# A change to a kernel

A Trainium2 kernel in raw Bass. Each change is traced through the code before it is run; then its result is given, and at the end why.

## The inputs

From the reference program:

~~~python
kernel_name = 'mk_flamingo_gated_d1_seqx_r4_7a1491'
~~~

The reference program's inputs, by name, type and shape:

~~~text
x: float32 [16, 112, 256]
ctx_1024: float32 [16, 375, 256]
mask_Bx1xSxS2_if1: int32 [16, 1, 112, 375]
g_xattn: float32 [1]
g_ffn: float32 [1]
L0_xattn_Wq: float32 [256, 256]
L0_xattn_bq: float32 [256]
L0_xattn_Wo: float32 [256, 256]
L0_xattn_bo: float32 [256]
L0_ffn_rhs: float32 [256, 256]
~~~

## The kernel

This version passes the check below. Parts that the changes do not touch are left out, as marked.

~~~python
from contextlib import ExitStack
from concourse import mybir
F32 = mybir.dt.float32
BF16 = mybir.dt.bfloat16
I32 = mybir.dt.int32
ALU = mybir.AluOpType
ACT = mybir.ActivationFunctionType
AX_X = mybir.AxisListType.X
MASKED = -(2.0 ** 100)
ROUND = 1.5 * 2.0 ** 23
INT8_MAX = 127.0
LN_EPS = 1e-5
# ... lines 13 to 15 left out
HI, MID, LO = 0, 1, 2
Q_PARTS = (HI, HI, HI, MID, MID, LO)
K_PARTS = (HI, MID, LO, HI, MID, HI)
def flamingo_gated_block(nc, x, ctx_t, mask, g_xattn, g_ffn, wq_t, bq, wo_t, bo, rhs_t, out):
    NB, S, D = x.shape
    KEYS = mask.shape[2]
    P = 128
    DC = D // P
    H = 16
    DK = D // H
    HH = H // 2
    KPAD = 384
    KC = KPAD // P
    CHUNK = [min(P, KEYS - c * P) for c in range(KC)]
    G = 4
    NG = H // G
    UNITS = NG * KC
# ... lines 33 to 38 stand in the diff
    GROUPS = ((0, 1), (1, MB)) + tuple((b, b + MB) for b in range(MB, NB, MB))
    with ExitStack() as stack_:
        def sb(name, shape, dt=F32):
# ... lines 42 to 44 left out
        def sem(name):
            return stack_.enter_context(nc.semaphore(name))
        ident = sb("ident", [P, P])
        ident_bf = sb("ident_bf", [P, P], BF16)
        ones = sb("ones", [P, P])
        one_pairs = sb("one_pairs", [P, P])
        ones_bf = sb("ones_bf", [P, 1], BF16)
        wq_sb = sb("wq_sb", [P, DC, D])
# ... lines 53 to 57 left out
        tanh_g = sb("tanh_g", [S, 2])
# ... lines 59 to 66 left out
        scale_row = sb("scale_row", [S, D])
# ... lines 68 to 77 left out
        stats1 = sb("stats1", [S, 6])
# ... lines 79 to 99 left out
        o_t = sb("o_t", [P, NG * S])
        inv_sum = sb("inv_sum", [S, H])
        attn = sb("attn", [S, D])
# ... lines 103 to 108 left out
        centred = sb("centred", [S, D])
# ... lines 110 to 114 left out
        q_low = sb("q_low", [S, D])
        q_round = sb("q_round", [S, D])
        q_int_t = sb("q_int_t", [P, DC, S], BF16)
        ffn = sb("ffn", [S, D])
        final = sb("final", [S, 2, 2, D])
        rows_ps = [bank(f"rows_ps{i}") for i in range(NR)]
# ... lines 121 to 126 stand in the diff
        s_warm = sem("ones_matrix_ready")
        s_gates = sem("gates_loaded")
        s_ident = sem("ident_ready")
        s_const = sem("constants_ready")
        s_ones = [sem(f"ones_rows{i}_written") for i in range(NB4)]
# ... lines 132 to 134 left out
        s_tanh = sem("tanh_ready")
# ... lines 136 to 147 left out
        s_stats1 = sem("stats1_ready")
# ... lines 149 to 155 left out
        s_max = sem("row_max_ready")
# ... lines 157 to 159 left out
        s_pv = sem("pv_done")
        s_o = sem("o_t_copied")
        s_stats2 = sem("stats2_ready")
        s_rstd2 = sem("rstd2_ready")
        s_amax = sem("amax_ready")
# ... lines 165 to 170 stand in the diff
        JOBS = {
            1: [("v0", 2)], 2: [("m1", 0), ("v1", 2)], 3: [("ot", -1)], 4: [("k0", 3)], 5: [("q8", -2)],
# ... lines 173 to 185 stand in the diff
        def jobs_at(t, u):
# ... lines 187 to 197 stand in the diff
        KINDS = sorted({k for k, _ in order})
        s_job = {k: sem(f"job_{k}_ready") for k in KINDS}
        s_read = {k: sem(f"job_{k}_read") for k in KINDS}
        job_at = {job: i for i, job in enumerate(order)}
        def job_bank(kind, b):
            return job_ps[job_at[(kind, b)] % NJ]
        def has(b):
            return 0 <= b < NB
# ... lines 206 to 214 left out
        def _(sp):
            def load_x(j):
                if j >= 2:
                    sp.wait_ge(s_y, 2 * (j - 1))
                    sp.wait_ge(s_xbo, 2 * (j - 1))
                sp.dma_start(x_sb[:, j % 2, :, :], x[2 * j:2 * j + 2].rearrange("b s d -> s b d")
                             ).then_inc(s_x[j % 2], 16)
            def load_ctx(b):
                if b >= NC:
                    sp.wait_ge(s_job["k1"], b - NC + 1)
                sp.dma_start(ctx_sb[:, b % NC, :, :], ctx_t[b]).then_inc(s_ctx[b % NC], 16)
            def load_masks(i):
                bs = slice(*GROUPS[i])
                sp.dma_start(mask_sb[:, bs, :], mask[bs].rearrange("b s k -> s b k")).then_inc(s_mask[i], 16)
            def fill_stack(b, parts, src, dst, landed, part):
                if b >= NB4:
                    sp.wait_ge(s_st, UNITS * (b - NB4 + 1))
# ... lines 232 to 236 left out
            def fill_k(b, part):
                sp.wait_ge((s_khi, s_kmid, s_klo)[part], DC * (b + 1))
                fill_stack(b, K_PARTS, k_part, k_stack, s_kst, part)
            def fill_q(b, part):
                sp.wait_ge((s_qhi, s_qmid, s_qlo)[part], b + 1)
                fill_stack(b, Q_PARTS, q_part, q_stack, s_qst, part)
            def max_rows(b, a):
                sp.wait_ge(s_read[f"m{a}"], b + 1)
                if b >= NB4:
                    sp.wait_ge(s_st, UNITS * (b - NB4 + 1))
                sp.dma_start(q_stack[TERMS:STACK, b % NB4, :, a, :], m_t[:, a, :]).then_inc(s_mrow[a][b % 2], 16)
            load_x(0)
            sp.dma_start(wq_sb[:], wq_t).then_inc(s_wq, 16)
            load_ctx(0)
            sp.dma_start(bq_sb[:], bq).then_inc(s_bq, 16)
            load_ctx(1)
# ... lines 253 to 255 left out
            load_masks(0)
            sp.dma_start(rhs_sb[:], rhs_t).then_inc(s_rhs_w, 16)
            load_masks(1)
# ... lines 259 to 285 stand in the diff
                b = t - 2
                if NB - 2 <= b < NB:
                    sp.wait_ge(s_final, b + 1)
                    sp.dma_start(out[b], final[:, b // 2 % 2, b % 2, :]).then_inc(s_out[b // 2 % 2], 16)
                elif has(b) and b % 2 == 1:
# ... lines 291 to 293 left out
            stores = [16 * len(range(i, NB // 2, 2)) for i in range(2)]
            stores[(NB // 2 - 1) % 2] += 16
# ... lines 296 to 298 left out
        def _(pe):
            def bank_free(kind, b):
                i = job_at[(kind, b)]
                if i >= NJ:
                    k, bb = order[i - NJ]
                    pe.wait_ge(s_read[k], bb + 1)
            def mm(out_, lhs_t, rhs, start=True, stop=True):
                return nc.tensor.matmul(out_, lhs_t, rhs, start=start, stop=stop, skip_group_check=True)
# ... lines 307 to 312 left out
            def v_transpose(b, c):
                pe.wait_ge(s_read["k1"], b + 1)
# ... lines 315 to 318 left out
            def y_transpose(b):
                pe.wait_ge(s_y, b + 1)
                for c in range(DC):
                    ins = nc.tensor.transpose(job_bank("xt", b)[:, c * S:(c + 1) * S],
                                              y_sb[:, c * P:(c + 1) * P], ident[0:S, 0:S])
                return ins
            def q_projection(b):
                pe.wait_ge(s_read["xt"], b + 1)
                for a in range(DC):
                    for c in range(DC):
                        ins = mm(job_bank("qp", b)[:, a * S:(a + 1) * S], wq_sb[:, c, a * P:(a + 1) * P],
                                 y_t[:, c, :], c == 0, c == DC - 1)
                return ins
            def max_transpose(b, a):
                pe.wait_ge(s_mpart, 2 * b + a + 1)
                return nc.tensor.transpose(job_bank(f"m{a}", b)[0:3 * HH, 0:S // 2].bitcast(BF16),
                                           m_part[:, a, :, :].rearrange("q n h -> q (n h)"),
# ... lines 336 to 345 stand in the diff
                    ins = nc.tensor.transpose(job_bank("nt", b)[:, c * S:(c + 1) * S],
                                              attn[:, c * P:(c + 1) * P], ident[0:S, 0:S])
                return ins
            def out_projection(b):
                pe.wait_ge(s_wo, 16)
                pe.wait_ge(s_read["nt"], b + 1)
                for c in range(DC):
                    ins = mm(job_bank("wo", b)[0:S, 0:D], attn_t[:, c, :], wo_sb[:, c, :], c == 0, c == DC - 1)
                return ins
            def q_int_transpose(b):
                pe.wait_ge(s_qround, b + 1)
                for c in range(DC):
                    ins = nc.tensor.transpose(
                        job_bank("q8", b)[:, c * S:(c + 1) * S],
# ... lines 360 to 365 stand in the diff
                return ins
            run = {
                "k0": lambda b: k_projection(b, 0), "k1": lambda b: k_projection(b, 1),
                "v0": lambda b: v_transpose(b, 0), "v1": lambda b: v_transpose(b, 1),
                "v2": lambda b: v_transpose(b, 2), "xt": y_transpose, "qp": q_projection,
                "m0": lambda b: max_transpose(b, 0), "m1": lambda b: max_transpose(b, 1),
                "ot": o_transpose, "nt": attn_transpose, "wo": out_projection,
                "q8": q_int_transpose, "ff": ffn_product,
            }
            def row_scores(b, h):
# ... lines 376 to 378 left out
                r = H * b + h
                if r >= NR:
                    pe.wait_ge(s_max, r - NR + 1)
                mm(rows_ps[r % NR][0:S, 0:KEYS], q_stack[0:TERMS, b % NB4, h % HH, h // HH, :],
                   k_stack[0:TERMS, b % NB4, h % HH, h // HH, 0:KEYS]).then_inc(s_rows, 1)
            def scores_t(n, masked):
# ... lines 385 to 394 left out
                if masked:
                    mm(tile[:, 0:G * S].rearrange("k (j q) -> k j q", j=G), penalty[:, b, c * P:(c + 1) * P],
                       ident_bf[0:S, 0:S].unsqueeze(1).to_broadcast([S, G, S]), True, False)
                for j in range(G):
                    h = G * g + j
                    ins = mm(tile[:, j * S:(j + 1) * S],
                             k_stack[0:STACK, b % NB4, h % HH, h // HH, c * P:(c + 1) * P],
                             q_stack[0:STACK, b % NB4, h % HH, h // HH, :], not masked, not masked or j == G - 1)
                ins.then_inc(s_st, 1)
            def pv(n):
                b, g, c = n // UNITS, n % UNITS // KC, n % KC
                if n % UNITS == 0:
                    pe.wait_ge(s_read["v2"], b + 1)
# ... lines 408 to 415 stand in the diff
            def rhs_transpose(_):
                pe.wait_ge(s_rhs, 1)
                for c in range(DC):
                    for a in range(DC):
                        ins = nc.tensor.transpose(
                            job_bank("rt", 0)[:, (c * D + a * P) // 2:(c * D + (a + 1) * P) // 2].bitcast(BF16),
                            rhs_qt[:, a, c * P:(c + 1) * P], ident_bf[:, :])
                return ins
            def scale_broadcast(_):
                pe.wait_ge(s_diag, 1)
                for a in range(DC):
                    ins = mm(job_bank("sc", 0)[0:S, a * P:(a + 1) * P], ones[:, 0:S], scale_diag[:, a, :])
                return ins
            def sum_penalties(i):
                pe.wait_ge(s_pen, penalties_for(MB * i + 1))
                for b in range(MB * i, MB * (i + 1)):
                    ins = mm(job_bank(f"f{i}", 0)[0:1, 0:KEYS], ones_bf[0:S, 0:1], penalty[:, b, 0:KEYS],
                             b == MB * i, b == MB * (i + 1) - 1)
                return ins
# ... lines 435 to 440 stand in the diff
                    if has(t + 1):
                        for h in heads_in(t, u):
                            row_scores(t + 1, h)
                    if 0 <= n + 1 < UNITS * NB:
                        scores_t(n + 1, masked)
# ... lines 446 to 452 stand in the diff
            for _ in range(WARM_UP):
                mm(st_ps[0][:, 0:P], ones[:, :], ones[:, :])
# ... lines 455 to 457 left out
            for t in PERIODS:
# ... lines 459 to 462 left out
            with pe.If(unmasked):
                for t in PERIODS:
# ... lines 465 to 471 left out
        def _(act):
            step = [0]
            def settle(ins):
                step[0] += 1
                ins.then_inc(s_act, 1)
                act.wait_ge(s_act, step[0])
            def exp(n):
                b, c = n // UNITS, n % KC
                act.wait_ge(s_st, n + 1)
                if n >= NP_:
                    act.wait_ge(s_pv, n - NP_ + 1)
                nc.scalar.activation(p_t[0:CHUNK[c], n % NP_, :], st_ps[n % NT][0:CHUNK[c], 0:G * S],
                                     ACT.Exp).then_inc(s_p, 1)
            def k_copy(b, a):
                act.wait_ge(s_job[f"k{a}"], b + 1)
                if a == 0 and b >= 2:
                    act.wait_ge(s_job["v2"], b - 1)
                    act.wait_ge(s_krest, DC * (b - 1))
                nc.scalar.activation(k32[:, b % 2, a, :], job_bank(f"k{a}", b)[:, 0:KEYS], ACT.Identity,
                                     bias=bq_sb[:, a:a + 1]).then_inc(s_read[f"k{a}"], 1)
            def k_high(b, a):
                if a == 0 and b >= 2:
                    stacked(act, s_kst, b - 2, len(K_PARTS))
                act.wait_ge(s_read[f"k{a}"], b + 1)
                nc.scalar.copy(k_part[:, b % 2, HI, a, 0:KEYS], k32[:, b % 2, a, :]).then_inc(s_khi, 1)
            def v_copy(b, c):
                act.wait_ge(s_job[f"v{c}"], b + 1)
                if b == 0 and c == 0:
                    act.wait_ge(s_const, 3)
                if c == 0 and b >= 4:
                    act.wait_ge(s_pv, UNITS * (b - 3))
                n = CHUNK[c]
                nc.scalar.copy(
                    v_ones[0:n, b % 4, c, :, 0:DK].rearrange("k (a h) d -> k a h d", a=DC),
                    job_bank(f"v{c}", b)[0:n, 0:D].rearrange("k (a d h) -> k a h d", a=DC, d=DK),
                ).then_inc(s_read[f"v{c}"], 1)
            def y_copy(b):
                act.wait_ge(s_job["xt"], b + 1)
                if b >= 1:
                    act.wait_ge(s_job["qp"], b)
                nc.scalar.copy(y_t[:, :, :].rearrange("p c q -> p (c q)"),
                               job_bank("xt", b)[:, 0:DC * S]).then_inc(s_read["xt"], 1)
            def q_copy(b):
                act.wait_ge(s_job["qp"], b + 1)
                if b >= 1:
                    act.wait_ge(s_qrest, b)
                for a in range(DC):
                    ins = nc.scalar.activation(q32[:, a, :], job_bank("qp", b)[:, a * S:(a + 1) * S],
                                               ACT.Identity, bias=bq_scaled[:, a:a + 1], scale=DK ** -0.5)
                ins.then_inc(s_read["qp"], 1)
                act.wait_ge(s_read["qp"], b + 1)
                if b >= 2:
                    stacked(act, s_qst, b - 2, len(Q_PARTS))
                nc.scalar.copy(q_part[:, b % 2, HI, :, :], q32[:, :, :]).then_inc(s_qhi, 1)
            def max_copy(b, a):
                act.wait_ge(s_job[f"m{a}"], b + 1)
                if b >= 1:
                    act.wait_ge(s_mrow[a][(b - 1) % 2], 16 * ((b - 1) // 2 + 1))
# ... lines 530 to 539 stand in the diff
                    act.wait_ge(s_job["wo"], b)
                nc.scalar.copy(attn_t[:, :, :].rearrange("p c q -> p (c q)"),
                               job_bank("nt", b)[:, 0:DC * S]).then_inc(s_read["nt"], 1)
            def q_int_copy(b):
                act.wait_ge(s_job["q8"], b + 1)
                if b >= 1:
                    act.wait_ge(s_job["ff"], b)
                nc.scalar.activation(q_int_t[:, :, :].rearrange("p c q -> p (c q)"), job_bank("q8", b)[:, 0:DC * S],
                                     ACT.Copy, bias=-ROUND).then_inc(s_read["q8"], 1)
            def ones_rows(j, half):
                n = HH // 2
                rows = k_stack[TERMS:STACK, j, n * half:n * (half + 1), :, :].rearrange("p h a n -> p (h a n)")
                pairs = rows.bitcast(F32).rearrange("p (r n) -> p r n", n=P)
                nc.scalar.copy(pairs, one_pairs[TERMS:STACK, :].unsqueeze(1).to_broadcast([3, n * DC * KPAD // 2 // P, P])
                               ).then_inc(s_ones[j], 1)
            act.wait_ge(s_pairs, 1)
            for half in range(2):
                ones_rows(1, half)
            act.wait_ge(s_bq, 16)
            nc.scalar.mul(bq_scaled[:, :], bq_sb[:, :], DK ** -0.5).then_inc(s_bias, 1)
            act.wait_ge(s_bias, 1)
            def gate():
                act.wait_ge(s_gates, 16 * 3)
                nc.scalar.activation(tanh_g[:, :], gates[:, :], ACT.Tanh).then_inc(s_tanh, 1)
                act.wait_ge(s_tanh, 1)
                nc.scalar.activation(bo_row[:, :], bo_row[:, :], ACT.Copy, scale=tanh_g[:, 0:1]).then_inc(s_bo, 1)
            def fill_first_q(part):
                act.wait_ge((s_qhi, s_qmid, s_qlo)[part], 1)
                for i in [i for i, p in enumerate(Q_PARTS) if p == part]:
                    act.dma_start(
# ... lines 570 to 613 stand in the diff
                        max_copy(t, 1)
                    if u == 3 and has(t + 2):
                        v_copy(t + 2, 1)
                    if u == 5 and has(t + 3):
                        k_copy(t + 3, 0)
                    if t == NB and u == 4:
                        attn_copy(t - 1)
                    if u == 6 and has(t - 2):
# ... lines 622 to 631 stand in the diff
                        y_copy(t + 3)
                    if u == 11 and has(t + 3):
                        k_copy(t + 3, 1)
                        k_high(t + 3, 1)
        @block.vector
        def _(dve):
            step = [0]
            def settle(ins):
                step[0] += 1
                ins.then_inc(s_dve, 1)
                dve.wait_ge(s_dve, step[0])
            def max_of_row(b, h):
                r = H * b + h
# ... lines 645 to 649 left out
                nc.vector.tensor_tensor_reduce(
                    out=masked_scores[:, r % NR, :], in0=rows_ps[r % NR][0:S, 0:KEYS],
                    in1=penalty[:, b, 0:KEYS], scale=1.0, scalar=LOWEST, op0=ALU.add, op1=ALU.max,
                    accum_out=row_max[:, b % 2, h:h + 1]).then_inc(s_max, 1)
            def k_mid(b, a):
                dve.wait_ge(s_krest, DC * b + a + 1)
                if a == 0 and b >= 2:
                    stacked(dve, s_kst, b - 2, len(K_PARTS))
                nc.vector.tensor_copy(k_part[:, b % 2, MID, a, 0:KEYS], k_rest[:, a, :]).then_inc(s_kmid, 1)
            def q_mid(b):
                dve.wait_ge(s_qrest, b + 1)
                if b >= 2:
                    stacked(dve, s_qst, b - 2, len(Q_PARTS))
                nc.vector.tensor_copy(q_part[:, b % 2, MID, :, :], q_rest[:, :, :]).then_inc(s_qmid, 1)
            def x_statistics(b):
                dve.wait_ge(s_x[b // 2 % 2], 16 * (b // 4 + 1))
                settle(nc.vector.bn_stats(stats1[:, :], x_sb[:, b // 2 % 2, b % 2, :]))
                if b >= 1:
                    dve.wait_ge(s_rstd1, b)
                    dve.wait_ge(s_y, b)
                nc.vector.bn_aggr(mv1[:, :], stats1[:, :]).then_inc(s_stats1, 1)
            def normalise(b):
                dve.wait_ge(s_stats1, b + 1)
                dve.wait_ge(s_rstd1, b + 1)
                if b >= 1:
                    dve.wait_ge(s_job["xt"], b)
                nc.vector.tensor_scalar(y_sb[:, :], x_sb[:, b // 2 % 2, b % 2, :], mv1[:, 0:1], rstd1[:, 0:1],
                                        ALU.subtract, ALU.mult).then_inc(s_y, 1)
            def make_penalties(i):
                bs = slice(*GROUPS[i])
                dve.wait_ge(s_mask[i], 16)
                nc.vector.tensor_scalar(penalty[:, bs, 0:KEYS], mask_sb[:, bs, :], 0.0, MASKED,
                                        ALU.is_equal, ALU.mult).then_inc(s_pen, 1)
            def lowest_penalty(i):
                dve.wait_ge(s_job[f"f{i}"], 1)
                nc.vector.tensor_reduce(masked_min[:, i:i + 1], job_bank(f"f{i}", 0)[0:1, 0:KEYS], AX_X, ALU.min
                                        ).then_inc(s_read[f"f{i}"], 1)
            def mask_flag():
                for i in range(NB // MB):
                    dve.wait_ge(s_read[f"f{i}"], 1)
                nc.vector.tensor_reduce(lowest_min[:, :], masked_min[:, :], AX_X, ALU.min).then_inc(s_lowest, 1)
                dve.wait_ge(s_lowest, 1)
# ... lines 692 to 704 stand in the diff
                dve.wait_ge(s_job["wo"], b + 1)
                dve.wait_ge(s_xbo, b + 1)
                if b >= 2:
                    dve.wait_ge(s_final, b - 1)
                nc.vector.scalar_tensor_tensor(out=x1[:, b % 2, :], in0=job_bank("wo", b)[0:S, 0:D],
                                               scalar=tanh_g[:, 0:1], in1=x_bo[:, b % 6, :],
                                               op0=ALU.mult, op1=ALU.add).then_inc(s_read["wo"], 1)
                dve.wait_ge(s_read["wo"], b + 1)
                settle(nc.vector.bn_stats(stats2[:, :], x1[:, b % 2, :]))
# ... lines 714 to 717 left out
            def quant_scale_last():
# ... lines 719 to 724 left out
                dve.wait_ge(s_read["ff"], b - 1)
                nc.vector.tensor_scalar(row_scale[:, b % 2:b % 2 + 1], amax_n[:, :], 1.0 / INT8_MAX, None, ALU.mult)
                settle(nc.vector.reciprocal(inv_scale[:, :], amax_n[:, :]))
                nc.vector.tensor_scalar(to_int[:, :], inv_scale[:, :], rstd2[:, 0:1], INT8_MAX,
                                        ALU.mult, ALU.mult).then_inc(s_toint, 1)
            def centre(b):
# ... lines 731 to 733 left out
                settle(nc.vector.tensor_scalar(centred[:, :], x1[:, b % 2, :], mv2[:, 0:1], None, ALU.subtract))
                nc.vector.tensor_reduce(amax[:, :], centred[:, :], AX_X, ALU.max,
                                        apply_absolute_value=True).then_inc(s_amax, 1)
            def round_rows(b):
                dve.wait_ge(s_toint, b + 1)
                settle(nc.vector.tensor_scalar(q_low[:, :], centred[:, :], to_int[:, 0:1], INT8_MAX,
                                               ALU.mult, ALU.min))
                if b >= 1:
                    dve.wait_ge(s_job["q8"], b)
                nc.vector.tensor_scalar(q_round[:, :], q_low[:, :], -INT8_MAX, ROUND,
                                        ALU.max, ALU.add).then_inc(s_qround, 1)
# ... lines 745 to 750 stand in the diff
                                               scalar=row_scale[:, b % 2:b % 2 + 1], in1=scale_row[:, :],
                                               op0=ALU.mult, op1=ALU.mult).then_inc(s_read["ff"], 1)
            def add_up_last():
                b = NB - 1
                dve.wait_ge(s_read["ff"], b + 1)
# ... lines 756 to 760 left out
            def ffn_weight_scale():
                dve.wait_ge(s_rhs_w, 16)
                settle(nc.vector.tensor_reduce(rhs_amax[:, :], rhs_sb[:, :, :], AX_X, ALU.max,
                                               apply_absolute_value=True))
                settle(nc.vector.tensor_scalar(rhs_scale[:, :], rhs_amax[:, :], AMAX_FLOOR, 1.0 / INT8_MAX,
                                               ALU.max, ALU.mult))
                settle(nc.vector.reciprocal(rhs_inv[:, :], rhs_scale[:, :]))
            def ffn_weight_round():
                for a in range(DC):
                    ins = nc.vector.tensor_scalar(rhs_round[:, a, :], rhs_sb[:, a, :], rhs_inv[:, a:a + 1],
                                                  INT8_MAX, ALU.mult, ALU.min)
                settle(ins)
                settle(nc.vector.tensor_scalar(rhs_sb[:, :, :], rhs_round[:, :, :], -INT8_MAX, ROUND,
                                               ALU.max, ALU.add))
            def ffn_weight_int():
                nc.vector.tensor_scalar(rhs_qt[:, :, :], rhs_sb[:, :, :], -ROUND, None, ALU.add).then_inc(s_rhs, 1)
                dve.wait_ge(s_ident, 2)
                for a in range(DC):
# ... lines 779 to 811 stand in the diff
                    if u == 4 and has(t - 1) and t < NB:
                        divide_by_sum(t - 1)
                    if u == 10 and has(t - 1) and t < NB:
                        gated_residual(t - 1)
                    for h in heads:
                        max_of_row(t + 1, h)
# ... lines 818 to 824 stand in the diff
                        divide_by_sum(t - 1)
                    if u == 2 and has(t - 2):
                        round_rows(t - 2)
                    if u == 3 and has(t + 2) and t + 2 >= 2:
                        k_mid(t + 2, 1)
                    if u == 4 and has(t + 2) and t + 2 >= 2:
                        q_mid(t + 2)
                    if u == 4 and t == NB:
# ... lines 833 to 836 left out
                    if u == (6 if t >= 0 else 8) and has(t + 3):
                        normalise(t + 3)
                    if u == 7 and has(t - 2):
                        ffn_scale(t - 2)
                        if t - 2 == NB - 1:
                            add_up_last()
                    if u == 10 and has(t + 3) and t >= 0:
                        k_mid(t + 3, 0)
                    if u == 10 and has(t - 1) and t < NB:
                        spread_of_x1(t - 1)
                    if u == 11 and has(t - 1) and t < NB:
                        centre(t - 1)
                    if (t, u) in PENALTY_UNITS:
                        make_penalties(PENALTY_UNITS[(t, u)])
                    if (t, u) in MIN_UNITS:
# ... lines 852 to 861 stand in the diff
            def settle(ins):
                step[0] += 1
                ins.then_inc(s_pool, 1)
                pool.wait_ge(s_pool, step[0])
            def k_rest_of(b, a):
# ... lines 867 to 870 left out
                nc.gpsimd.tensor_tensor(k_rest[:, a, :], k32[:, b % 2, a, :], k_part[:, b % 2, HI, a, 0:KEYS],
                                        ALU.subtract).then_inc(s_krest, 1)
            def k_low(b, a):
# ... lines 874 to 877 left out
                nc.gpsimd.tensor_tensor(k_part[:, b % 2, LO, a, 0:KEYS], k_rest[:, a, :],
                                        k_part[:, b % 2, MID, a, 0:KEYS], ALU.subtract).then_inc(s_klo, 1)
            def q_rest_of(b):
                pool.wait_ge(s_qhi, b + 1)
                if b >= 1:
                    pool.wait_ge(s_qmid, b)
                    pool.wait_ge(s_qlo, b)
                nc.gpsimd.tensor_tensor(q_rest[:, :, :], q32[:, :, :], q_part[:, b % 2, HI, :, :],
                                        ALU.subtract).then_inc(s_qrest, 1)
            def q_low_of(b):
                pool.wait_ge(s_qrest, b + 1)
                pool.wait_ge(s_qmid, b + 1)
                nc.gpsimd.tensor_tensor(q_part[:, b % 2, LO, :, :], q_rest[:, :, :],
                                        q_part[:, b % 2, MID, :, :], ALU.subtract).then_inc(s_qlo, 1)
            def split_max(b, a):
                pool.wait_ge(s_max, H * b + HH * (a + 1))
                if b >= 1:
                    pool.wait_ge(s_job[f"m{a}"], b)
# ... lines 896 to 904 left out
            def add_bo(b):
                pool.wait_ge(s_bo, 1)
                pool.wait_ge(s_x[b // 2 % 2], 16 * (b // 4 + 1))
                if b >= 6:
                    pool.wait_ge(s_read["wo"], b - 5)
                nc.gpsimd.tensor_tensor(x_bo[:, b % 6, :], x_sb[:, b // 2 % 2, b % 2, :], bo_row[:, :],
                                        ALU.add).then_inc(s_xbo, 1)
            def rstd_of_x(b):
                pool.wait_ge(s_stats1, b + 1)
                if b >= 1:
                    pool.wait_ge(s_y, b)
                settle(nc.gpsimd.tensor_scalar(var1[:, :], mv1[:, 1:2], LN_EPS, 1.0, ALU.add, ALU.mult))
                nc.gpsimd.tensor_tensor(rstd1[:, :], var1[:, :], minus_half[:, :], ALU.pow).then_inc(s_rstd1, 1)
# ... lines 918 to 923 left out
            def quant_scale(b):
# ... lines 925 to 928 left out
                if b >= 2:
                    pool.wait_ge(s_read["ff"], b - 1)
# ... lines 931 to 936 left out
                nc.gpsimd.tensor_tensor(to_int[:, :], inv_scale[:, :], rstd2[:, :], ALU.mult).then_inc(s_toint, 1)
            def add_up(b):
                pool.wait_ge(s_read["ff"], b + 1)
# ... lines 940 to 943 left out
            nc.gpsimd.memset(ones[:, :], 1.0).then_inc(s_warm, 1)
            nc.gpsimd.memset(one_pairs[:, :], TWO_BF16_ONES).then_inc(s_pairs, 1)
            settle(nc.gpsimd.memset(ident[:, :], 0.0))
            nc.gpsimd.affine_select(out=ident[:, :], in_=ident[:, :], compare_op=ALU.not_equal, fill=1.0,
                                    base=0, pattern=[[-1, P]], channel_multiplier=1).then_inc(s_ident, 1)
            pool.wait_ge(s_ident, 1)
            nc.gpsimd.tensor_copy(ident_bf[:, :], ident[:, :]).then_inc(s_ident, 1)
            settle(nc.gpsimd.memset(minus_half[:, :], -0.5))
            settle(nc.gpsimd.memset(ones_bf[:, :], 1.0))
            settle(nc.gpsimd.memset(minus_one[:, :], -1.0))
            settle(nc.gpsimd.memset(k_part[:, :, :, :, KEYS:KPAD].rearrange("p j n a k -> p (j n a) k"), 0.0))
# ... lines 955 to 973 stand in the diff
            add_bo(1)
            k_rest_of(2, 0)
            for t in PERIODS[3:]:
                for u in range(UNITS):
                    if u == 0 and has(t):
                        split_max(t, 1)
                    if u == 0 and has(t - 2) and t - 2 < NB - 1:
# ... lines 981 to 985 left out
                    if u == 2 and has(t + 2):
                        q_rest_of(t + 2)
# ... lines 988 to 1041 left out
~~~

## The check

Each version is built for the chip and then run in the instruction-level simulator with its race detector on. The run must end, and the outputs must be finite and agree with the reference within bounds. A version can fail by a data race, a semaphore race, a deadlock, NaN or inf, wrong values, a read of memory that it has not written, or a refusal by the build. The simulator fills memory that was never written with NaN and refuses most reads of bytes that still belong to an earlier tile. The race detector takes semaphore waits and drains, with what follows from them, as order. Queue order serves between TensorE's matmuls and transposes, except in the row-tile case below; on another engine it does not order a compute instruction's write after an earlier compute instruction's read, whatever the distance. It also counts as data races, when nothing orders them, two engines on one PSUM bank and 32-partition quadrant, reads included; two matmuls from different row tiles of one tiling mode into one bank and quadrant; and two Pool instructions in which different Q7 cores both read or both write the same 16 partitions, the cores being counted from each operand's start partition. A wait on an engine's compute instruction covers its earlier compute instructions. Most reads of SBUF or PSUM bytes last written under another tensor's name are refused, padding included.

## Change 1, to the kernel above

~~~diff
--- before.py
+++ after.py
@@ -33,6 +33,7 @@
     TERMS = DK * len(Q_PARTS)
     STACK = TERMS + 3
     VW = DK + 1
+    O_ROWS = 32 * (G - 1) + VW
     NR, NT, NJ, NP_, NB4 = 3, 2, 2, 6, 4
     MB, NC = 4, 4
     assert NB % MB == 0 and NB % 2 == 0
@@ -121,6 +122,7 @@
         st_ps = [bank(f"st_ps{i}") for i in range(NT)]
         o_ps = bank("o_ps")
         job_ps = [bank(f"job_ps{i}") for i in range(NJ)]
+        ot_last_ps, o_last_ps, warm_ps = rows_ps
         s_wq = sem("wq_loaded")
         s_rhs_w = sem("ffn_weight_loaded")
         s_wo = sem("wo_loaded")
@@ -165,6 +167,8 @@
         s_toint = sem("to_int_ready")
         s_qround = sem("q_rounded")
         s_final = sem("final_ready")
+        s_olast = sem("last_group_copied")
+        s_otlast = sem("last_group_transposed")
         s_dve = sem("vector_step")
         s_act = sem("scalar_step")
         s_pool = sem("gpsimd_step")
@@ -173,13 +177,11 @@
             6: [("v2", 2)], 7: [("nt", -1), ("ff", -2)], 8: [("m0", 1)], 9: [("xt", 3), ("wo", -1)],
             10: [("k1", 3)], 11: [("qp", 3)],
         }
-        FIRST_JOBS = {4: [("xt", 3)], 5: [("k0", 3)], 6: [("qp", 3)], 7: [("k1", 3)]}
-        THIRD_JOBS = {4: [("v0", 2)], 5: [("v1", 2)], 6: [("m0", 1)], 7: [("v2", 2)], 8: [("k0", 3)],
-                      9: [("xt", 3)], 11: [("k1", 3), ("qp", 3)]}
-        SECOND_JOBS = {1: [("k0", 3)], 2: [("k1", 3)], 3: [("xt", 3)], 4: [("qp", 3)],
-                       6: [("v0", 2)], 7: [("v1", 2)], 8: [("v2", 2)]}
-        ONCE_JOBS = {(0, 0): [("f0", 0)], (0, 8): [("f1", 0)], (1, 3): [("f2", 0)], (1, 6): [("f3", 0)],
-                     (2, 0): [("rt", 0)], (2, 4): [("sc", 0)]}
+        FIRST_JOBS = {4: [("xt", 3)], 5: [("k0", 3)], 6: [("qp", 3)], 7: [("k1", 3)], 8: [("xt", 4)], 9: [("qp", 4)]}
+        SECOND_JOBS = {1: [("k0", 3)], 2: [("k1", 3)], 6: [("v0", 2)], 7: [("v1", 2)], 8: [("v2", 2)]}
+        THIRD_JOBS = {4: [("rt", 1)], 5: [("sc", 1)], 6: [("m0", 1)], 7: [("v0", 2)], 8: [("v1", 2), ("v2", 2)],
+                      9: [("k0", 3)], 10: [("k1", 3)], 11: [("xt", 3), ("qp", 3)]}
+        ONCE_JOBS = {(0, 0): [("f0", 0)], (0, 8): [("f1", 0)], (1, 3): [("f2", 0)], (1, 6): [("f3", 0)]}
         PERIODS = range(-3, NB + 2)
         START = PERIODS[0]
         LAST_JOBS = {3: [("ot", -1)], 4: [("nt", -1)], 5: [("wo", -1)], 7: [("q8", -2)], 8: [("ff", -2)]}
@@ -187,11 +189,12 @@
             table = {START: FIRST_JOBS, START + 1: SECOND_JOBS, -1: THIRD_JOBS, NB: LAST_JOBS}.get(t, JOBS)
             return [(k, t + lag) for k, lag in table.get(u, []) if 0 <= t + lag < NB] + ONCE_JOBS.get((t, u), [])
         PENALTY_UNITS = {(-1, 11): 1, (0, 5): 2, (0, 11): 3, (1, 3): 4}
-        MASK_LOADS = {-1: (2,), 0: (3, 4)}
+        MASK_LOADS = {0: (3, 4)}
         MIN_UNITS = ((0, 1), (0, 9), (1, 4), (1, 7))
-        ROWS_UNIT, SCALE_UNIT = (2, 0), (2, 4)
         FIRST_BRANCHED = 2
         WARM_UP = 10
+        KEEP_WARM = {(-2, 8): 6, (NB, 3): 2, (NB, 4): 2, (NB, 8): 12, (NB + 1, 5): 1}
+        LAST_GROUP = UNITS * NB - KC
         ROW_HEADS = (1, 2, 1, 2, 1, 1, 1, 2, 1, 2, 1, 1)
         FIRST_ROW_HEADS = (2, 2, 2, 2, 1, 1, 1, 1, 1, 1, 1, 1)
         order = [job for t in PERIODS for u in range(UNITS) for job in jobs_at(t, u)]
@@ -259,27 +262,35 @@
             fill_q(0, HI)
             for part in (HI, MID, LO):
                 fill_k(0, part)
-            for t in PERIODS:
-                if has(t + 2) and t + 2 >= 1:
+            fill_q(1, HI)
+            load_ctx(2)
+            load_x(1)
+            fill_k(1, HI)
+            fill_q(1, MID)
+            fill_k(1, MID)
+            fill_q(1, LO)
+            max_rows(0, 0)
+            fill_k(1, LO)
+            load_masks(2)
+            load_ctx(3)
+            for t in PERIODS[3:]:
+                if has(t + 2):
                     fill_k(t + 2, HI)
                     fill_q(t + 2, HI)
                 if has(t):
                     max_rows(t, 1)
-                if has(t + 2) and t + 2 >= 1:
+                if has(t + 2):
                     fill_k(t + 2, MID)
                     fill_q(t + 2, MID)
-                if t < 0 and has(t + 1):
-                    max_rows(t + 1, 0)
-                if has(t + 2) and t + 2 >= 1:
                     fill_k(t + 2, LO)
                     fill_q(t + 2, LO)
-                if t >= 0 and has(t + 1):
+                if has(t + 1):
                     max_rows(t + 1, 0)
                 for i in MASK_LOADS.get(t, ()):
                     load_masks(i)
-                if 2 <= t + 4 < NB:
+                if has(t + 4):
                     load_ctx(t + 4)
-                if t % 2 == 0 and 1 <= (t + 4) // 2 < NB // 2:
+                if t % 2 == 0 and (t + 4) // 2 < NB // 2:
                     load_x((t + 4) // 2)
                 if t == 0:
                     sp.dma_start(wo_sb[:], wo_t).then_inc(s_wo, 16)
@@ -336,10 +347,15 @@
                                            ident_bf[0:S, 0:S])
             def o_transpose(b):
                 pe.wait_ge(s_o, b + 1)
-                for g in range(NG):
+                for g in range(NG if b < NB - 1 else NG - 1):
                     ins = nc.tensor.transpose(job_bank("ot", b)[0:S, g * P:(g + 1) * P],
                                               o_t[:, g * S:(g + 1) * S], ident[:, :])
                 return ins
+            def last_group_transpose():
+                pe.wait_ge(s_olast, 1)
+                pe.wait_ge(s_max, H * NB)
+                nc.tensor.transpose(ot_last_ps[0:S, 0:O_ROWS], o_t[0:O_ROWS, (NG - 1) * S:NG * S],
+                                    ident[0:O_ROWS, 0:O_ROWS]).then_inc(s_otlast, 1)
             def attn_transpose(b):
                 pe.wait_ge(s_read["ot"], b + 1)
                 for c in range(DC):
@@ -360,6 +376,8 @@
                         q_round[:, c * P:(c + 1) * P], ident[0:S, 0:S])
                 return ins
             def ffn_product(b):
+                if b == 0:
+                    pe.wait_ge(s_read["rt"], 1)
                 pe.wait_ge(s_read["q8"], b + 1)
                 for c in range(DC):
                     ins = mm(job_bank("ff", b)[0:S, 0:D], q_int_t[:, c, :], rhs_q[:, c, :], c == 0, c == DC - 1)
@@ -408,8 +426,11 @@
                     if b >= 1:
                         pe.wait_ge(s_o, b)
                 pe.wait_ge(s_p, n + 1)
+                if n == LAST_GROUP:
+                    pe.wait_ge(s_max, H * NB)
+                o = o_ps[:, g * S:(g + 1) * S] if n < LAST_GROUP else o_last_ps[:, 0:S]
                 for j in range(G):
-                    ins = mm(o_ps[32 * j:32 * j + VW, g * S:(g + 1) * S],
+                    ins = mm(o[32 * j:32 * j + VW, :],
                              v_ones[0:CHUNK[c], b % 4, c, G * g + j, :],
                              p_t[0:CHUNK[c], n % NP_, j * S:(j + 1) * S], c == 0, c == KC - 1)
                 ins.then_inc(s_pv, 1)
@@ -435,6 +456,9 @@
             run |= {"rt": rhs_transpose, "sc": scale_broadcast,
                     "f0": lambda _: sum_penalties(0), "f1": lambda _: sum_penalties(1),
                     "f2": lambda _: sum_penalties(2), "f3": lambda _: sum_penalties(3)}
+            def keep_warm(count):
+                for _ in range(count):
+                    mm(warm_ps[:, 0:P], ones[:, :], ones[:, :])
             def period(t, masked):
                 for u in range(UNITS):
                     n = UNITS * t + u
@@ -446,7 +470,18 @@
                     for kind, b in jobs_at(t, u):
                         bank_free(kind, b)
                         run[kind](b).then_inc(s_job[kind], 1)
-                    if 0 <= n - 1 < UNITS * NB and (n - 1) % KC == KC - 1:
+                    if t == NB and u == 3:
+                        last_group_transpose()
+                    if (t, u) in KEEP_WARM:
+                        if t >= 0:
+                            pe.wait_ge(s_max, H * NB)
+                        keep_warm(KEEP_WARM[(t, u)])
+                    if n == LAST_GROUP + 1:
+                        for m in range(n - 1 - KC, n):
+                            pv(m)
+                    elif LAST_GROUP < n - 1 < UNITS * NB:
+                        pv(n - 1)
+                    elif 0 <= n - 1 < LAST_GROUP - 1 and (n - 1) % KC == KC - 1:
                         for m in range(n - KC, n):
                             pv(m)
             pe.wait_ge(s_warm, 1)
@@ -530,10 +565,14 @@
                 nc.scalar.copy(m_t[:, a, :], job_bank(f"m{a}", b)[0:3 * HH, 0:S // 2].bitcast(BF16)
                                ).then_inc(s_read[f"m{a}"], 1)
             def o_copy(b):
-                act.wait_ge(s_pv, UNITS * (b + 1))
+                n = NG if b < NB - 1 else NG - 1
+                act.wait_ge(s_pv, UNITS * b + KC * n)
                 if b >= 1:
                     act.wait_ge(s_job["ot"], b)
-                nc.scalar.copy(o_t[:, :], o_ps[:, 0:NG * S]).then_inc(s_o, 1)
+                nc.scalar.copy(o_t[:, 0:n * S], o_ps[:, 0:n * S]).then_inc(s_o, 1)
+            def last_group_copy():
+                act.wait_ge(s_pv, UNITS * NB)
+                nc.scalar.copy(o_t[0:O_ROWS, (NG - 1) * S:NG * S], o_last_ps[0:O_ROWS, 0:S]).then_inc(s_olast, 1)
             def attn_copy(b):
                 act.wait_ge(s_job["nt"], b + 1)
                 if b >= 1:
@@ -570,44 +609,57 @@
                         q_stack[i:TERMS:len(Q_PARTS), 0, :, :, :].rearrange("d h a n -> d (h a n)"),
                         q_part[:, 0, part, :, :].rearrange("p a n -> p (a n)")
                     ).then_inc(s_qst[0], 16)
+            def ffn_weight_rows():
+                act.wait_ge(s_job["rt"], 1)
+                nc.scalar.copy(rhs_q[:, :, :].rearrange("p c n -> p (c n)"),
+                               job_bank("rt", 0)[:, 0:DC * D // 2].bitcast(BF16)).then_inc(s_read["rt"], 1)
+            def ffn_scale_row():
+                act.wait_ge(s_job["sc"], 1)
+                nc.scalar.activation(scale_row[:, :], job_bank("sc", 0)[0:S, 0:D], ACT.Copy, scale=tanh_g[:, 1:2]
+                                     ).then_inc(s_read["sc"], 1)
             y_copy(0)
             k_copy(0, 0)
             k_high(0, 0)
             q_copy(0)
             k_copy(0, 1)
             k_high(0, 1)
+            y_copy(1)
             fill_first_q(MID)
             fill_first_q(LO)
+            q_copy(1)
             k_copy(1, 0)
             k_high(1, 0)
             k_copy(1, 1)
             k_high(1, 1)
-            y_copy(1)
-            q_copy(1)
             for c in range(KC):
                 v_copy(0, c)
             gate()
-            v_copy(1, 0)
-            v_copy(1, 1)
+            ffn_weight_rows()
+            ffn_scale_row()
+            for half in range(2):
+                ones_rows(2, half)
             max_copy(0, 0)
-            v_copy(1, 2)
+            for c in range(KC):
+                v_copy(1, c)
             k_copy(2, 0)
             k_high(2, 0)
-            y_copy(2)
+            k_copy(2, 1)
             for t in PERIODS[3:]:
                 for u in range(UNITS):
                     n = UNITS * t + u
                     if 0 <= n < UNITS * NB:
                         exp(n)
-                    if t in (0, 1) and u in (6, 9):
-                        ones_rows(t + 2, 0 if u == 6 else 1)
+                    if t == 0 and u in (6, 9):
+                        ones_rows(3, 0 if u == 6 else 1)
                     if t == 0 and u == 0:
-                        k_copy(2, 1)
                         k_high(2, 1)
+                        y_copy(2)
                     if u == 0 and has(t + 2):
                         q_copy(t + 2)
                     if u == 1 and has(t - 1):
                         o_copy(t - 1)
+                        if t == NB:
+                            last_group_copy()
                     if u == 1 and has(t + 2):
                         v_copy(t + 2, 0)
                     if u == 2 and has(t):
@@ -622,10 +674,10 @@
                         q_int_copy(t - 2)
                     if u == 6 and has(t + 2):
                         v_copy(t + 2, 2)
+                    if u == 7 and has(t + 3):
+                        k_high(t + 3, 0)
                     if u == 7 and has(t - 1) and t < NB:
                         attn_copy(t - 1)
-                    if u == 7 and has(t + 3):
-                        k_high(t + 3, 0)
                     if u == 8 and has(t + 1):
                         max_copy(t + 1, 0)
                     if u == 9 and has(t + 3):
@@ -692,13 +744,20 @@
                 nc.vector.tensor_scalar(unmasked_flag[:, :], lowest_min[:, :], 0.0, None,
                                         ALU.is_ge).then_inc(s_flag, 1)
             def divide_by_sum(b):
+                n = H if b < NB - 1 else H - G
                 dve.wait_ge(s_job["ot"], b + 1)
-                o = job_bank("ot", b)[0:S, :].rearrange("q (h w) -> q h w", h=H)
-                settle(nc.vector.reciprocal(inv_sum[:, :], o[:, :, DK]))
+                o = job_bank("ot", b)[0:S, 0:32 * n].rearrange("q (h w) -> q h w", h=n)
+                settle(nc.vector.reciprocal(inv_sum[:, 0:n], o[:, :, DK]))
                 if b >= 1:
                     dve.wait_ge(s_job["nt"], b)
-                ins = nc.vector.tensor_tensor(attn[:, :].rearrange("q (h d) -> q h d", h=H), o[:, :, 0:DK],
-                                              inv_sum[:, :].unsqueeze(2).to_broadcast([S, H, DK]), ALU.mult)
+                ins = nc.vector.tensor_tensor(attn[:, 0:n * DK].rearrange("q (h d) -> q h d", h=n), o[:, :, 0:DK],
+                                              inv_sum[:, 0:n].unsqueeze(2).to_broadcast([S, n, DK]), ALU.mult)
+                if b == NB - 1:
+                    dve.wait_ge(s_otlast, 1)
+                    o = ot_last_ps[0:S, 0:32 * G].rearrange("q (h w) -> q h w", h=G)
+                    settle(nc.vector.reciprocal(inv_sum[:, n:H], o[:, :, DK]))
+                    ins = nc.vector.tensor_tensor(attn[:, n * DK:].rearrange("q (h d) -> q h d", h=G), o[:, :, 0:DK],
+                                                  inv_sum[:, n:H].unsqueeze(2).to_broadcast([S, G, DK]), ALU.mult)
                 ins.then_inc(s_read["ot"], 1)
                 dve.wait_ge(s_read["ot"], b + 1)
             def gated_residual(b):
@@ -745,6 +804,8 @@
             def ffn_scale(b):
                 dve.wait_ge(s_job["ff"], b + 1)
                 dve.wait_ge(s_toint, b + 1)
+                if b == 0:
+                    dve.wait_ge(s_read["sc"], 1)
                 if b >= 1:
                     dve.wait_ge(s_final, b)
                 nc.vector.scalar_tensor_tensor(out=ffn[:, :], in0=job_bank("ff", b)[0:S, 0:D],
@@ -779,33 +840,23 @@
                     ins = nc.vector.tensor_scalar(scale_diag[:, a, :], ident[:, :], rhs_scale[:, a:a + 1], None,
                                                   ALU.mult)
                 ins.then_inc(s_diag, 1)
-            def ffn_weight_rows():
-                dve.wait_ge(s_job["rt"], 1)
-                nc.vector.tensor_copy(rhs_q[:, :, :].rearrange("p c n -> p (c n)"),
-                                      job_bank("rt", 0)[:, 0:DC * D // 2].bitcast(BF16)).then_inc(s_read["rt"], 1)
-            def ffn_scale_row():
-                dve.wait_ge(s_job["sc"], 1)
-                dve.wait_ge(s_tanh, 1)
-                nc.vector.tensor_scalar(scale_row[:, :], job_bank("sc", 0)[0:S, 0:D], tanh_g[:, 1:2], None,
-                                        ALU.mult).then_inc(s_read["sc"], 1)
-                dve.wait_ge(s_read["sc"], 1)
             nc.vector.memset(o_ps[:, :], 0.0).then_inc(s_const, 1)
             nc.vector.memset(v_ones[:, :, :, :, DK:VW], 1.0).then_inc(s_const, 1)
             x_statistics(0)
             normalise(0)
+            x_statistics(1)
+            normalise(1)
             nc.vector.memset(k_stack[TERMS:STACK, 0, :, :, :].rearrange("p h a n -> p (h a n)").bitcast(F32), TWO_BF16_ONES
                              ).then_inc(s_ones[0], 2)
             k_mid(0, 0)
             q_mid(0)
-            x_statistics(1)
             make_penalties(0)
+            ffn_weight_scale()
             k_mid(0, 1)
-            normalise(1)
-            ffn_weight_scale()
+            ffn_weight_round()
+            ffn_weight_int()
+            q_mid(1)
             k_mid(1, 0)
-            ffn_weight_round()
-            k_mid(1, 1)
-            ffn_weight_int()
             for t in PERIODS[2:]:
                 for u in range(UNITS):
                     heads = list(heads_in(t, u)) if has(t + 1) else []
@@ -818,7 +869,7 @@
                     if u == (1 if t >= 0 else 5) and has(t + 3):
                         x_statistics(t + 3)
                     if t == -1 and u == 1:
-                        q_mid(1)
+                        k_mid(1, 1)
                     if t == 0 and u == 1:
                         k_mid(2, 0)
                     if u == 1 and t == NB:
@@ -852,10 +903,6 @@
                         lowest_penalty(MIN_UNITS.index((t, u)))
                     if (t, u) == MIN_UNITS[-1]:
                         mask_flag()
-                    if (t, u) == ROWS_UNIT:
-                        ffn_weight_rows()
-                    if (t, u) == SCALE_UNIT:
-                        ffn_scale_row()
         @block.gpsimd
         def _(pool):
             step = [0]
@@ -955,19 +1002,19 @@
             pool.wait_ge(s_ident, 2)
             nc.gpsimd.memset(penalty[:, :, KEYS:KPAD], 0.0).then_inc(s_const, 1)
             rstd_of_x(0)
+            rstd_of_x(1)
             k_rest_of(0, 0)
             q_rest_of(0)
             k_low(0, 0)
             q_low_of(0)
             k_rest_of(0, 1)
             k_low(0, 1)
-            rstd_of_x(1)
+            q_rest_of(1)
+            q_low_of(1)
             k_rest_of(1, 0)
             k_low(1, 0)
             k_rest_of(1, 1)
             k_low(1, 1)
-            q_rest_of(1)
-            q_low_of(1)
             split_max(0, 0)
             rstd_of_x(2)
             add_bo(0)
~~~

### Trace

1. The diff, in order.
- Names: O_ROWS = 32*3 + VW. `ot_last_ps, o_last_ps, warm_ps = rows_ps` alias the three row banks. New semaphores s_olast, s_otlast.
- Job tables: xt/qp of batch 1 move to t=-3; rt/sc move to t=-1; KEEP_WARM and LAST_GROUP are added.
- SP: the prelude is unrolled, then the loop runs from t=0.
- PE: o_transpose drops the last group of the last batch; last_group_transpose, new pv schedule, keep_warm, and a wait on s_read["rt"].
- ACT: last_group_copy, ffn_weight_rows and ffn_scale_row arrive; ones_rows(2) and several copies move.
- DVE: divide_by_sum is split for the last batch; ffn_scale waits s_read["sc"]; the prelude is reordered.
- Pool: rstd_of_x(1), q_rest_of(1), q_low_of(1) move earlier.

2. Constants. STACK = 6*DK+3 must fit 128 partitions and `[0:S, 0:32 * n]` takes 32 columns per head; heads fill `attn` as H*DK = D with D a multiple of 128. DK=16, D=256, DC=2, VW=17, O_ROWS=113 fit. KC=3, NG=4, UNITS=12. Four f jobs with MB=4 indicate NB=16.

3. Job order. t=-3: xt0, k0_0, qp0, k1_0, xt1, qp1. t=-2: k0_1, k1_1, v0_0, v1_0, v2_0. t=-1: rt, sc, m0_0, v0_1, v1_1, v2_1, k0_2, k1_2, xt2, qp2. t=0 starts with f0, v0_2, m1_0. No job is missing or doubled, and indices per kind rise. `run["rt"]` gets b = -1+1 = 0, matching `job_bank("rt", 0)`.

4. Does the two-bank ring deadlock against the ACT order? Each job waits for the read of the job two before. ACT reads xt0, k0_0, qp0, k1_0, xt1, qp1, k0_1, k1_1, v*_0, rt, sc, m0_0, v*_1, k0_2, k1_2, then exp(0), xt2, qp2: the same order as the jobs. exp(0) needs scores_t(0), issued at t=-1, u=11 before that unit's jobs, so it does not depend on xt2. f0 needs xt2's read, which follows exp(0). No cycle.

5. Early normalisation. `x_statistics(1)` waits s_rstd1>=1 and s_y>=1, both after normalise(0). Pool's rstd_of_x(1) waits s_stats1>=2 and s_y>=1; normalise(1) waits s_rstd1>=2 and s_job["xt"]>=1. PE's xt0 needs y0, not y1. stats1 rewritten while bn_aggr(0) reads? normalise(0) already waited s_stats1>=1. var1 rewritten under the first pow? s_y>=1 follows s_rstd1>=1. Both close.

6. The q chain of batch 1. ACT q_copy(1) follows fill_first_q(LO), so it needs s_qlo=1. Pool reaches q_low_of(0) after k_low(0,0), which needs k_mid(0,0); DVE issues k_mid(0,0), q_mid(0) before anything of batch 1. q_copy(1) waits s_qrest>=1 before rewriting q32. Then Pool q_rest_of(1) needs s_qhi=2, s_qmid=1, s_qlo=1; DVE q_mid(1) precedes k_mid(1,0), and Pool k_rest_of(1,0) follows q_low_of(1). DVE k_mid(1,1) at t=-1, u=1 needs s_krest=4, with s_khi=4 from ACT before v_copy(0). No cycle.

7. SP. fill_q(1,HI), ctx2, x1, fill_k(1,HI), both MID, fill_q(1,LO), max_rows(0,0), fill_k(1,LO), masks 2, ctx3. The loop at t=0 takes batch 2, ctx 4, x pair 2, masks 3 and 4. Every load occurs once. Is x1 late for x_statistics(2) at t=-1, u=5? It only sits behind fill_q(1,HI), needing s_qhi=2. max_rows(0,0) needs max_copy(0,0), and m0_0 needs eight row maxima; these depend on batch 0 stacks and k_mid(1,1), not on a later SP entry. Closed.

8. ffn weights on ACT. rt reads rhs_qt after s_rhs; sc reads scale_diag after s_diag; DVE's ffn_weight_int runs before its t=-1 loop. ACT reads the rt bank as 256 words = 512 bf16, the size of rhs_q; bf16 PSUM reads are legal. scale_row uses `scale=tanh_g[:, 1:2]`, written on ACT and waited through s_tanh in gate(). The removed DVE order is replaced by `pe.wait_ge(s_read["rt"], 1)` at b=0 and `dve.wait_ge(s_read["sc"], 1)`. As the PE wait stands under a Python condition, both of PE's branch copies of t=2 carry it.

9. ones_rows: row block 0 by DVE, 1 and 2 in the ACT prelude, 3 at t=0, u=6 and 9. Each s_ones gets 2. Block 3 is first needed for batch 3's row scores at t=2. Closed.

10. pv schedule. LAST_GROUP = 192-3 = 189. Groups through index 185 go out as before, the last with n-1=185. At n=190, `range(186, 190)` issues 186..189; at n=191 pv(190); at n=192 pv(191). No gap, s_pv reaches 192. exp(189), exp(190), exp(191) need s_pv>=184, 185, 186, and 186 entries are issued before n=190. scores_t is ahead of pv in the unit. No deadlock.

11. New PSUM tenants. pv(189) writes rows_ps[1] after s_max>=256, so every DVE read of row banks has completed. s_max is reached in DVE's period t=14, before t=15, u=10. The row-score matmuls into that bank are also complete by then, as each max follows s_rows. Each head starts its own quadrant with c==0, and the PSUM page of the Trainium skill says start clears bits per bank and quadrant; the next two chunks accumulate. Matmuls into rows_ps[2] at (-2,8) precede any row score, by TensorE queue order, and those at t=16 wait for s_max.

12. Are the gaps in o_last_ps written? `o_last_ps[0:O_ROWS, 0:S]` is read, but pv fills partitions 0-16, 32-48, 64-80, 96-112. There is no memset here, unlike o_ps. Partitions 17-31, 49-63, 81-95 hold old row scores if S >= 96, since rows_ps[1] was written at `[0:S, 0:KEYS]`, and KEYS over 256 (three chunks) covers S columns. Those scores are finite and under the same tensor's name. G*S and NG*S in one bank only bound S by 128. Below 96, partitions 81-95 would be unwritten. Cutting the copy at 113 rather than 128 fits an S between 96 and 127: rows 113 up may be unwritten while every gap below is covered. This is left as the open risk, not a proven fault.

13. Last-group path. o_copy(15) waits s_pv >= 180+9 = 189 and copies 3*S columns of o_ps; PE no longer writes o_ps. last_group_copy waits 192 and writes o_t's fourth block; its earlier reader o_transpose(14) is covered by s_job["ot"]>=15. The concurrent o_transpose(15) reads blocks 0-2 only. last_group_transpose waits s_olast, writes rows_ps[0] columns 0:113.

14. divide_by_sum(15): the first 12 heads come from 384 columns. The other four wait s_otlast and read columns up to 96+16=112, all written. inv_sum halves are disjoint, the reciprocal settles before its reader. PE at (16,3) needs a bank read from period 15 and ACT's s_o and s_olast from (16,1), none of which waits for DVE's (16,1), so DVE's wait there ends. The final increment follows both attn writes.

15. k_high before attn_copy at u=7: its stacked wait concerns batch t+1, filled by SP one period earlier. No cycle.

16. Weighing: no ordering or count fault was found. The riskiest access is the read of o_last_ps's gap partitions; `mm(rows_ps[r % NR][0:S, 0:KEYS], ...)` supplies them with finite values if S is at least 96, which the 113-row cut suggests. A failure, if any, would be an unwritten read there. The forecast is a pass.

Verdict before the run: it passes the check (chance of passing: 82 in 100).

### Result

The version passed the check. It also gave the right result on a Trainium2 chip.

## Why change 1 passed

A near version failed with a data race:

~~~text
RaceCondition: Single-core race (core 0)
WRITE(stats1) without proper synchronization with prior op READ(stats1) which is DVE instruction #4, but this WRITE is only synchronized with DVE instructions through #3.
Prior Instruction I-8594 : DVE BNStatsAggregate wait:S[vector_step]>=1 out=[dt.float32@mv1_set:[[2, 112], [1, 2]]] in=[dt.float32@stats1_set:[[6, 112], [1, 6]]]  update:S[stats1_ready]++1
Current Instruction I-8596 : DVE BNStats wait:S[x_loaded0]>=16 out=[dt.float32@stats1_set:[[6, 112], [1, 6]]] in=[dt.float32@x_sb_set+256:[[1024, 112], [1, 256]]]  update:S[vector_step]++1
~~~

From that version to this one:

~~~diff
--- before.py
+++ after.py
@@ -844,6 +844,6 @@
             nc.vector.memset(v_ones[:, :, :, :, DK:VW], 1.0).then_inc(s_const, 1)
             x_statistics(0)
+            normalise(0)
             x_statistics(1)
-            normalise(0)
             normalise(1)
             nc.vector.memset(k_stack[TERMS:STACK, 0, :, :, :].rearrange("p h a n -> p (h a n)").bitcast(F32), TWO_BF16_ONES
~~~

The change moves batch 1's normalisation to the front, and `stats1` is one buffer for all batches. `x_statistics(1)` opens with `settle(nc.vector.bn_stats(stats1[:, :], ...))`, whose only earlier wait in that function is on `s_x`. Its waits on `s_rstd1` and `s_y` come after that write. Something ahead must therefore cover batch 0's `bn_aggr`, which reads `stats1`.

In this version `normalise(0)` stands between the two. Its `dve.wait_ge(s_stats1, b + 1)` with b=0 is met only by that `bn_aggr`.

The near version called `x_statistics(1)` first. The message names the pair: BNStatsAggregate I-8594, DVE instruction #4, reads `stats1`, and BNStats I-8596 rewrites it, synchronised only through #3. The `vector_step>=1` wait covers the first `bn_stats`, not the aggregate. By the check's rule, queue order outside TensorE does not order a compute instruction's write after an earlier compute instruction's read.

The other delicate read is `o_last_ps[0:O_ROWS, 0:S]`. The message's shapes give S = 112, so row scores wrote partitions 0 to 111 of that bank, and `pv` writes 96 to 112. All 113 rows are written.

The trace in hindsight. The forecast was right. Step 5 decided it: "normalise(0) already waited s_stats1>=1" is the order the near version lacked.

Step 6: "before anything of batch 1" is false; `x_statistics(1)` and `normalise(1)` precede `k_mid(0, 0)`.

Step 7: "It only sits behind fill_q(1,HI)" is false; `load_ctx(2)` and batch 0's fills also precede `load_x(1)`, among them `fill_k(0, LO)`, which waits `s_klo` >= 2.

Step 9: "first needed for batch 3's row scores" is false; those read `0:TERMS`. `scores_t(36)`, issued at t=2, u=11, first reads the ones rows.

Step 12's doubt is settled by S = 112. Step 6 leans on left-out waits in `k_low` and `k_rest_of`.

To carry over. When a prologue is reordered so that a second batch's first write to a single shared buffer moves earlier, check that a wait or an explicit drain that covers the completion of the previous batch's reader comes before that write; waits inside the same function but after the write do not protect it.
